# A change to a kernel

A Trainium2 kernel in Tile for eight cores. Each change is traced through the code before it is run; then its result is given, and at the end why.

## The inputs

From the reference program:

~~~python
kernel_name = 'mk_adj_preln_d1_adj_r2_1bcdfb'
_drawn_inputs = setup_float32
def setup_float32(seed: int=0):
    np.random.seed(seed)
    _w = jnp.asarray
    def _rec_inputs():
        import jax
        import jax.numpy as jnp
        _gk = jax.random.key(0)
        x = 7.22e-05 + 1 * jax.random.normal(jax.random.fold_in(_gk, 1), (64, 128, 1024), jnp.float32)
        _a = jax.random.bernoulli(jax.random.fold_in(_gk, 2), 0.015625, (128, 128))
        _a = jnp.logical_or(_a, jnp.swapaxes(_a, -1, -2))
        _a = jnp.logical_or(_a, jnp.eye(128, dtype=bool))
        _af = _a.astype(jnp.float32)
        _af = _af * jax.random.uniform(jax.random.fold_in(_gk, 3), (128, 128), jnp.float32, 0.05, 0.27663)
        adj = _af
        return (x, adj)
    x, adj = _rec_inputs()
    def _L0_gnn_setup():
        import jax, jax.numpy as jnp
        import numpy as np
        N, B, T = (1024, 16, 128)
        key = jax.random.key(0)
        k1, k2, k3, k4 = jax.random.split(key, 4)
        x = jax.random.normal(k1, (B, T, N), dtype=jnp.float32)
        weight = jax.random.normal(k2, (T, T), dtype=jnp.float32) * (1.0 / np.sqrt(T))
        bias = jax.random.normal(k3, (T,), dtype=jnp.float32) * 0.01
        u = jax.random.uniform(k4, (N * N, 2), dtype=jnp.float32, minval=1e-06, maxval=1.0 - 1e-06)
        gumbel = -jnp.log(-jnp.log(u))
        return {'x': x, 'weight': weight, 'bias': bias, 'gumbel': gumbel}
    _L0_gnn_all = _L0_gnn_setup()
    _L0_gnn_in = {k: v for k, v in _L0_gnn_all.items() if k in ('bias', 'gumbel')}
    del _L0_gnn_all
    return {'x': x, 'adj': adj, 'L0_gnn_bias': _L0_gnn_in['bias'], 'L0_gnn_gumbel': _L0_gnn_in['gumbel']}
def setup_float32(seed=0):
    import zlib
    import numpy as np
    out = dict(_drawn_inputs(seed))
    spreads = {}
    factors = {'L0_gnn_bias': 6.086, 'L0_gnn_gumbel': 8.0}
    for name, (base, spread) in spreads.items():
        noise = np.random.default_rng([zlib.crc32(name.encode()), seed]).standard_normal(out[name].shape)
        drawn = base * np.exp(spread * noise) if base else spread * noise
        out[name] = jnp.asarray(drawn.astype(out[name].dtype))
    for name, factor in factors.items():
        out[name] = (out[name] * factor).astype(out[name].dtype)
    return out
def setup_inputs():
    return {k: jnp.asarray(v).astype(jnp.bfloat16) for k, v in setup_float32(0).items()}
~~~

## The kernel

This version passes the check below.

~~~python
import numpy as np
from concourse import mybir, bass
from concourse.libnrt import PhysicalAddress, get_dma_mask_from_physical, logical_to_physical_core_id
F32 = mybir.dt.float32
BF = mybir.dt.bfloat16
OP = mybir.AluOpType
AF = mybir.ActivationFunctionType
GROUPS = [list(range(8))]
BIG = 3.0e38
def input_shard_spec():
    return {"x": (("core_a", "core_b", "hbm"), None, None)}
def routes(arm):
    me = arm.logical % 8
    base = arm.logical - me
    phys = [logical_to_physical_core_id(base + r, arm.node_id_4, trn_type="TRN2") for r in range(8)]
    mask = get_dma_mask_from_physical(phys[me], phys[0])
    return me, PhysicalAddress.from_phys(phys[0], node_id=arm.node_id_4), mask
def kernel(tc, ins, outs):
    nc = tc.nc
    x, w, bias, gum = ins["x"], ins["adj"], ins["L0_gnn_bias"], ins["L0_gnn_gumbel"]
    out = outs[0]
    V, S, G, T = nc.vector, nc.scalar, nc.gpsimd, nc.tensor
    idtab = nc.inline_tensor(np.eye(128, dtype=np.float32))
    pid = nc.partition_id()
    NP = 4
    PW = 1024 // NP
    pcs = [slice(PW * i, PW * i + PW) for i in range(NP)]
    with tc.sbuf_pool(name="sb", bufs=1) as P:
        X = P.tile([128, 8, 1024], BF, name="X")
        RECV = P.tile([128, 7, 8, 1024], BF, name="RECV")
        XW = P.tile([128, 8, 8, 128], BF, name="XW")
        WALL = P.tile([128, 8, 1024], BF, name="WALL")
        XR = P.tile([128, 8, 128], BF, name="XR")
        XNALL = P.tile([128, 8, 128], BF, name="XNALL")
        DB = P.tile([128, 8, 128], BF, name="DB")
        NMALL = RECV[:, 2, :, :]
        H = RECV[:, 6, :, :]
        def scratch(slot, kb, n, dt):
            v = RECV[:, slot - 1, :, :].rearrange("p u n -> p (u n)")[:, 512 * kb:512 * kb + n * (2 if dt is F32 else 1)]
            return v.bitcast(dt) if dt is not BF else v
        early = tc.psum_pool(name="ps", bufs=1)
        PP = early.__enter__()
        n_ps = [0]
        def bank(tag, w=512, bufs=1):
            n_ps[0] += 1
            return PP.tile([128, w], F32, name=f"ps{n_ps[0]}", tag=tag, bufs=bufs)
        def ps():
            return bank("r", 1024, 2)
        Q0, Q1, H1 = slice(0, 256), slice(256, 512), slice(512, 1024)
        chunks = [(Q0, 0, 1), (Q0, 1, 2), (Q0, 2, 4), (Q0, 4, 6), (Q0, 6, 8), (Q1, 0, 2), (Q1, 2, 4), (Q1, 4, 6), (Q1, 6, 8)]
        chunks += [(H1, u, u + 1) for u in range(8)]
        with tc.manual_schedule(), tc.collective(replica_groups=GROUPS, shared_outs=[t[:] for t in (RECV, WALL, XR, XNALL, DB)], sems=3 + NP + 3 + 2 * len(chunks)) as cc:
            s_xr, s_xn, s_d = cc.sems[:3]
            s_n, s_w, s_out = cc.sems[3:3 + NP], cc.sems[3 + NP:6 + NP], cc.sems[6 + NP:]
            wsb = P.tile([128, 128], BF, name="wsb")
            idf = P.tile([128, 128], F32, name="idf")
            bsb = P.tile([128, 1], BF, name="bsb")
            grow = scratch(6, 0, 2048, BF).rearrange("p (j two) -> p j two", two=2)
            gcol = scratch(6, 4, 2048, BF).rearrange("p (c j two) -> p c j two", c=8, two=2)
            g3 = gum[:, :].rearrange("(i j) two -> i j two", j=1024)
            for b in range(8):
                nc.sync.dma_start(out=X[:, b, :], in_=x[b, :, :])
                if b == 1:
                    nc.sync.dma_start(out=idf[:], in_=idtab[:, :])
                    nc.sync.dma_start(out=wsb[:], in_=w[:, :])
            nc.sync.dma_start(out=gcol, in_=g3[:, bass.ds(pid * 128, 128), :].rearrange("(c p) j two -> p c j two", p=128))
            nc.sync.dma_start(out=grow, in_=g3[bass.ds(pid * 128, 128), :, :])
            nc.sync.dma_start(out=bsb[:], in_=bias[:].rearrange("(p a) -> p a", a=1))
            onesb = P.tile([128, 128], BF, name="onesb")
            epst = P.tile([128, 1], F32, name="epst")
            EW = P.tile([128, 256], BF, name="EW")
            negI = P.tile([128, 128], F32, name="negI")
            bsf = P.tile([128, 1], F32, name="bsf")
            idb = EW[:, 0:128]
            EW32 = P.tile([128, 256], BF, name="EW32")
            mhalf = P.tile([128, 1], F32, name="mhalf")
            warm = P.tile([128, 1], F32, name="warm")
            G.memset(epst[:], 1e-5)
            G.memset(mhalf[:], -0.5)
            G.memset(onesb[:], 1.0)
            S.activation(warm[:], epst[:], AF.Sqrt)
            G.tensor_copy(out=EW[:, 0:128], in_=idf[:])
            G.tensor_copy(out=EW[:, 128:256], in_=wsb[:])
            G.tensor_scalar(EW32[:], EW[:], 32.0, None, OP.mult)
            stat = P.tile([128, 8, 8], F32, name="stat")
            bst = P.tile([128, 2, 6], F32, name="bst")
            scr = scratch(4, 8, 1024, BF)
            sc2 = scratch(4, 10, 1024, BF)
            EWB = scratch(4, 4, 2048, BF).rearrange("p (b n) -> p b n", b=8)
            xs_ps = [bank("a0"), bank("a1")]
            st = lambda b, k: stat[:, b, k:k + 1]
            DT_TILES = (7,)
            def stats(b):
                if b in DT_TILES:
                    V.bn_stats(out=bst[:, 0, :], in_=X[:, b, 0:512])
                    V.bn_stats(out=bst[:, 1, :], in_=X[:, b, 512:1024])
                else:
                    V.tensor_scalar(scr, X[:, b, :], 1.0, 0.0, OP.mult, OP.add, accum_out=st(b, 0))
            def stats2(b):
                if b in DT_TILES:
                    V.bn_aggr(out=stat[:, b, 5:7], in_=bst[:])
                    S.activation(st(b, 3), st(b, 6), AF.Sqrt, bias=epst[:], scale=1.0)
                    V.tensor_scalar(st(b, 1), st(b, 5), -1.0, None, OP.mult)
                else:
                    V.tensor_scalar(st(b, 1), st(b, 0), -1.0 / 1024, None, OP.mult)
                    S.activation(sc2, X[:, b, :], AF.Square, bias=st(b, 1), scale=1.0, accum_out=st(b, 2))
                    if b < 6:
                        G.tensor_scalar(st(b, 3), st(b, 2), 1024e-5, None, OP.add)
                        G.tensor_tensor(st(b, 4), st(b, 3), mhalf[:], OP.pow)
                    else:
                        S.activation(st(b, 3), st(b, 2), AF.Sqrt, bias=epst[:], scale=1.0 / 1024)
                    if b == 0:
                        G.tensor_scalar(EWB[:, b, :], EW32[:], st(b, 4), None, OP.mult)
            def relu(b):
                V.tensor_scalar(H[:, b, :], X[:, b, :], st(b, 1), 0.0, OP.add, OP.max)
            def norm(b):
                if b >= 6:
                    V.reciprocal(st(b, 4), st(b, 3))
                if b > 0:
                    V.tensor_scalar(EWB[:, b, :], (EW if b >= 6 else EW32)[:], st(b, 4), None, OP.mult)
                for h in range(2):
                    T.matmul(xs_ps[h][:], lhsT=EWB[:, b, 0:128], rhs=H[:, b, 512 * h:512 * h + 512], start=(b == 0), stop=(b == 7))
            def xw_mm(b):
                xw_ps = ps()
                for c in range(8):
                    T.matmul(xw_ps[:, 128 * c:128 * c + 128], lhsT=H[:, b, 128 * c:128 * c + 128], rhs=EWB[:, b, 128:256], start=True, stop=True)
                return xw_ps
            def xw_evac(b, xw_ps, eng="S"):
                o, i = XW[:, :, b, :], xw_ps[:].rearrange("p (c o) -> p c o", c=8)
                if eng == "S":
                    S.activation(o, i, AF.Copy)
                else:
                    V.tensor_copy(out=o, in_=i)
            xws = {}
            for b in range(8):
                stats(b)
                if b >= 1:
                    relu(b - 1)
                stats2(b)
                if b >= 2:
                    norm(b - 2)
                if b in (4, 5):
                    xws[b - 4] = xw_mm(b - 4)
            relu(7)
            norm(6)
            norm(7)
            xp = P.tile([128, 1024], BF, name="xp")
            V.tensor_copy(out=xp[:, 0:512], in_=xs_ps[0][:])
            S.activation(xp[:, 512:1024], xs_ps[1][:], AF.Copy)
            inc = cc.remote_dma_broadcast_einops(XR[:], xp[:].rearrange("p (s f) -> p s f", s=8), remote_sem=s_xr, rearrange="R p S f -> S p R f")
            cc.wait_inc(s_xr, inc, acquire=[XR[:]])
            Dcol = scratch(5, 0, 1024, F32).rearrange("p (c s) -> p c s", c=8)
            Drow = scratch(5, 8, 1024, F32)
            M = scratch(5, 12, 1024, F32)
            DT = scratch(4, 0, 1024, F32)
            G.tensor_tensor(Drow, grow[:, :, 1], grow[:, :, 0], OP.subtract)
            V.tensor_tensor(Dcol, gcol[:, :, :, 1], gcol[:, :, :, 0], OP.subtract)
            xw_evac(0, xws[0])
            xw_evac(1, xws[1])
            spare = bank("m2")
            def keep_warm(n):
                for k in range(n):
                    T.matmul(spare[:], lhsT=onesb[:], rhs=xp[:, 0:512], start=True, stop=True)
            keep_warm(4)
            xa_ps = bank("m1")
            xaT = xa_ps[:, 0:128]
            for r in range(8):
                T.matmul(xaT, lhsT=XR[:, r, :], rhs=idb, start=(r == 0), stop=(r == 7))
            dt_ps = ps()
            for c in range(8):
                T.transpose(dt_ps[:, 128 * c:128 * c + 128], Dcol[:, c, :], idf[:])
            sq = P.tile([128, 128], BF, name="sq")
            XAT = P.tile([128, 128], BF, name="XAT")
            DG = P.tile([128, 128], BF, name="DG")
            nr = P.tile([128, 4], F32, name="nr")
            S.activation(sq[:], xaT, AF.Square, accum_out=nr[:, 0:1])
            V.tensor_copy(out=XAT[:], in_=xaT)
            S.activation(nr[:, 1:2], nr[:, 0:1], AF.Sqrt)
            V.tensor_scalar(nr[:, 2:3], nr[:, 1:2], 64e-12, None, OP.max)
            V.reciprocal(nr[:, 3:4], nr[:, 2:3])
            V.tensor_scalar(DG[:], idb, nr[:, 3:4], None, OP.mult)
            xnp = xa_ps[:, 256:384]
            T.matmul(xnp, lhsT=XAT[:], rhs=DG[:], start=True, stop=True)
            xws[2] = xw_mm(2)
            keep_warm(4)
            xn = P.tile([128, 128], BF, name="xn")
            V.tensor_copy(out=xn[:], in_=xnp)
            inc = cc.remote_dma_broadcast_einops(XNALL[:], xn[:], remote_sem=s_xn, repeat="R p f -> S p R f")
            cc.wait_inc(s_xn, inc, acquire=[XNALL[:]])
            G.tensor_scalar(negI[:], idf[:], -BIG, None, OP.mult)
            V.tensor_tensor(M, Drow, dt_ps[:], OP.min)
            S.activation(DT, dt_ps[:], AF.Copy)
            xw_evac(2, xws[2])
            V.tensor_tensor(M[:, bass.ds(pid * 128, 128)], M[:, bass.ds(pid * 128, 128)], negI[:], OP.add)
            cos = [bank("a0"), bank("a1")]
            nm = P.tile([128, 1024], BF, name="nm")
            cnt = P.tile([128, NP + 2], F32, name="cnt")
            for h in range(2):
                T.matmul(cos[h][:], lhsT=xn[:], rhs=XNALL[:, 4 * h:4 * h + 4, :], start=True, stop=True)
            xws[3] = xw_mm(3)
            xw_evac(3, xws[3])
            for i, sl in enumerate(pcs):
                V.scalar_tensor_tensor(nm[:, sl], cos[i // 2][:, PW * (i % 2):PW * (i % 2) + PW], 1.0, M[:, sl], OP.mult, OP.is_gt, accum_out=cnt[:, i:i + 1])
                inc = cc.remote_dma_broadcast_einops(NMALL[:, :, sl], nm[:, sl], remote_sem=s_n[i], repeat="R p f -> S p R f")
                cc.wait_inc(s_n[i], inc, acquire=[NMALL[:, :, sl]])
            nmT = P.tile([128, 8, 128], BF, name="nmT")
            tp = bank("m1")
            tpb = tp[:].bitcast(BF)
            for c in range(8):
                T.transpose(tpb[:, 128 * c:128 * c + 128], nm[:, 128 * c:128 * c + 128], idb)
            S.activation(nmT[:].rearrange("p c s -> p (c s)"), tpb, AF.Copy)
            xws[4] = xw_mm(4)
            xw_evac(4, xws[4])
            A = P.tile([128, 1024], BF, name="A")
            AT = P.tile([128, 1024], BF, name="AT")
            NE = P.tile([128, 128], BF, name="NE")
            for t, d in ((AT, DT), (A, Drow)):
                for h in range(2):
                    V.tensor_tensor(t[:, 512 * h:512 * h + 512], cos[h][:], d[:, 512 * h:512 * h + 512], OP.is_gt)
            V.reduce_sum(out=cnt[:, NP:NP + 1], in_=cnt[:, 0:NP], axis=mybir.AxisListType.X)
            V.tensor_scalar(cnt[:, NP + 1:NP + 2], cnt[:, NP:NP + 1], 1.5, -1.0, OP.is_lt, OP.mult)
            V.tensor_scalar(NE[:], idb, cnt[:, NP + 1:NP + 2], 1.0, OP.mult, OP.add)
            for t in (AT, A):
                V.tensor_tensor(t[:, bass.ds(pid * 128, 128)], t[:, bass.ds(pid * 128, 128)], NE[:], OP.mult)
            C2 = P.tile([128, 1024], BF, name="C2")
            W = P.tile([128, 1024], BF, name="W")
            WT = P.tile([128, 1024], BF, name="WT")
            deg = P.tile([128, NP], F32, name="deg")
            c_ps = [bank("m2"), bank("m1")]
            for i, sl in enumerate(pcs):
                cp = c_ps[i % 2][:, PW * (i // 2):PW * (i // 2) + PW]
                for c in range(8):
                    T.matmul(cp, lhsT=nmT[:, c, :], rhs=NMALL[:, c, sl], start=(c == 0), stop=(c == 7))
                S.activation(C2[:, sl], cp, AF.Square)
                V.scalar_tensor_tensor(WT[:, sl], C2[:, sl], 1.0, AT[:, sl], OP.mult, OP.mult, accum_out=deg[:, i:i + 1])
                if i < NP - 1:
                    V.tensor_tensor(W[:, sl], C2[:, sl], A[:, sl], OP.mult)
                    xws[5 + i] = xw_mm(5 + i)
                    if i < 2:
                        xw_evac(5 + i, xws[5 + i])
            dg = P.tile([128, 6], F32, name="dg")
            V.reduce_sum(out=dg[:, 0:1], in_=deg[:], axis=mybir.AxisListType.X)
            V.tensor_scalar(dg[:, 1:2], dg[:, 0:1], 1.0, None, OP.max)
            S.activation(dg[:, 2:3], dg[:, 1:2], AF.Sqrt)
            V.tensor_tensor(W[:, pcs[-1]], C2[:, pcs[-1]], A[:, pcs[-1]], OP.mult)
            V.tensor_scalar(dg[:, 3:4], dg[:, 0:1], 0.0, None, OP.is_gt)
            V.reciprocal(dg[:, 4:5], dg[:, 2:3])
            V.tensor_scalar(dg[:, 5:6], dg[:, 4:5], dg[:, 3:4], None, OP.mult)
            WS = P.tile([128, 1024], BF, name="WS")
            RD = P.tile([128, 128], BF, name="RD")
            dbo = P.tile([128, 128], BF, name="dbo")
            db_ps = bank("m1")
            spare = bank("m2")
            keep_warm(4)
            wsl = [Q0, Q1, H1]
            def send_w(i):
                inc = cc.remote_dma_broadcast_einops(WALL[:, :, wsl[i]], WS[:, wsl[i]], remote_sem=s_w[i], repeat="R p f -> S p R f")
                cc.wait_inc(s_w[i], inc, acquire=[WALL[:, :, wsl[i]]])
            V.tensor_scalar(WS[:, Q0], W[:, Q0], dg[:, 5:6], None, OP.mult)
            send_w(0)
            V.tensor_scalar(RD[:], idb, dg[:, 5:6], None, OP.mult)
            T.matmul(db_ps[:, 0:128], lhsT=onesb[:], rhs=RD[:], start=True, stop=True)
            S.activation(dbo[:], db_ps[:, 0:128], AF.Copy)
            incd = cc.remote_dma_broadcast_einops(DB[:], dbo[:], remote_sem=s_d, repeat="R p f -> S p R f")
            cc.wait_inc(s_d, incd, acquire=[DB[:]])
            V.tensor_scalar(WS[:, Q1], W[:, Q1], dg[:, 5:6], None, OP.mult)
            V.tensor_scalar(WS[:, H1], W[:, H1], dg[:, 5:6], None, OP.mult)
            send_w(1)
            S.activation(bsf[:], bsb[:], AF.Copy)
            xw_evac(7, xws[7])
            keep_warm(8)
            early.__exit__(None, None, None)
            DBf = DB[:].rearrange("p r f -> p (r f)")
            late = tc.psum_pool(name="mps", bufs=8)
            MP = late.__enter__()
            def compute(i):
                sl, ua, ub = chunks[i]
                n = sl.stop - sl.start
                for u in range(ua, ub):
                    mp = MP.tile([128, 512], F32, name=f"mp{u}_{sl.start}", tag="mp")
                    for c in range(8):
                        T.matmul(mp[:, 0:n], lhsT=XW[:, c, u, :], rhs=WALL[:, c, sl], start=(c == 0), stop=(c == 7))
                    tmp = P.tile([128, 512], BF, name=f"tmp{u}_{sl.start}", tag="tmp", bufs=4)
                    V.tensor_tensor(tmp[:, 0:n], mp[:, 0:n], DBf[:, sl], OP.mult)
                    V.scalar_tensor_tensor(X[:, u, sl], tmp[:, 0:n], bsf[:], X[:, u, sl], OP.add, OP.add)
            def deliver(ids):
                for arm in tc.SwitchCoreId([mybir.EngineType.Pool], n=512):
                    me, pa, mask = routes(arm)
                    for i in ids:
                        sl, ua, ub = chunks[i]
                        for k in range(2):
                            cs = s_out[2 * i + k]
                            if me == 0:
                                if k == 0:
                                    cc.wait_inc(cs, 48 * (ub - ua), acquire=[RECV[:, 0:3, ua:ub, sl]])
                                else:
                                    cc.wait_inc(cs, 32 * (ub - ua), acquire=[RECV[:, 3:7, ua:ub, sl]])
                            elif (me >= 4) == (k == 1):
                                for u in range(ua, ub):
                                    cc.remote_dma_fused([bass.RemoteDMATransfer(dma_engine_mask=mask, srcs=[X[:, u, sl]], dsts=[bass.Dst(RECV[:, me - 1, u, sl], rid=pa.rid, pnc=pa.pnc, write_sem=cs.sem)])])
            compute(0)
            compute(1)
            deliver([0, 1])
            send_w(2)
            for i in range(2, len(chunks)):
                compute(i)
            deliver(range(2, len(chunks)))
            late.__exit__(None, None, None)
        with tc.If(pid == 0):
            o4 = out[:, :, :].rearrange("(r b) o d -> o r b d", r=8)
            for sl, ua, ub in chunks:
                for u in range(ua, ub):
                    nc.sync.dma_start(out=o4[:, 0, u, sl], in_=X[:, u, sl])
                for ra, rb in ((1, 4), (4, 8)):
                    for u in range(ua, ub):
                        nc.sync.dma_start(out=o4[:, ra:rb, u, sl], in_=RECV[:, ra - 1:rb - 1, u, sl])
~~~

## The check

Each version is built for the chip and then run in the instruction-level simulator with its race detector on. The run must end, and the outputs must be finite and agree with the reference within bounds. A version can fail by a data race, a semaphore race, a deadlock, NaN or inf, wrong values, a read of memory that it has not written, or a refusal by the build. The simulator fills memory that was never written with NaN and refuses most reads of bytes that still belong to an earlier tile. Tile gives a tile its slot at its first write; tiles of one tag take their slots in the order in which the code first writes them, while other ready work may be reordered; a deadlock over slots is found when the kernel is built. The race detector takes semaphore waits and drains, with what follows from them, as order. Queue order serves between TensorE's matmuls and transposes, except in the row-tile case below; on another engine it does not order a compute instruction's write after an earlier compute instruction's read, whatever the distance. It also counts as data races, when nothing orders them, two engines on one PSUM bank and 32-partition quadrant, reads included; two matmuls from different row tiles of one tiling mode into one bank and quadrant; and two Pool instructions in which different Q7 cores both read or both write the same 16 partitions, the cores being counted from each operand's start partition. A wait on an engine's compute instruction covers its earlier compute instructions. Most reads of SBUF or PSUM bytes last written under another tensor's name are refused, padding included.

## Change 1, to the kernel above

~~~diff
--- before.py
+++ after.py
@@ -22,9 +22,8 @@
     V, S, G, T = nc.vector, nc.scalar, nc.gpsimd, nc.tensor
     idtab = nc.inline_tensor(np.eye(128, dtype=np.float32))
     pid = nc.partition_id()
-    NP = 4
-    PW = 1024 // NP
-    pcs = [slice(PW * i, PW * i + PW) for i in range(NP)]
+    pcs = [slice(0, 256), slice(256, 512), slice(512, 768), slice(768, 896), slice(896, 1024)]
+    NP = len(pcs)
     with tc.sbuf_pool(name="sb", bufs=1) as P:
         X = P.tile([128, 8, 1024], BF, name="X")
         RECV = P.tile([128, 7, 8, 1024], BF, name="RECV")
@@ -33,8 +32,10 @@
         XR = P.tile([128, 8, 128], BF, name="XR")
         XNALL = P.tile([128, 8, 128], BF, name="XNALL")
         DB = P.tile([128, 8, 128], BF, name="DB")
+        DALL = P.tile([128, 8], F32, name="DALL")
         NMALL = RECV[:, 2, :, :]
-        H = RECV[:, 6, :, :]
+        HX = P.tile([128, 3, 1024], BF, name="HX")
+        H = [RECV[:, 6, b, :] for b in range(5)] + [HX[:, b, :] for b in range(3)]
         def scratch(slot, kb, n, dt):
             v = RECV[:, slot - 1, :, :].rearrange("p u n -> p (u n)")[:, 512 * kb:512 * kb + n * (2 if dt is F32 else 1)]
             return v.bitcast(dt) if dt is not BF else v
@@ -47,11 +48,10 @@
         def ps():
             return bank("r", 1024, 2)
         Q0, Q1, H1 = slice(0, 256), slice(256, 512), slice(512, 1024)
-        chunks = [(Q0, 0, 1), (Q0, 1, 2), (Q0, 2, 4), (Q0, 4, 6), (Q0, 6, 8), (Q1, 0, 2), (Q1, 2, 4), (Q1, 4, 6), (Q1, 6, 8)]
-        chunks += [(H1, u, u + 1) for u in range(8)]
-        with tc.manual_schedule(), tc.collective(replica_groups=GROUPS, shared_outs=[t[:] for t in (RECV, WALL, XR, XNALL, DB)], sems=3 + NP + 3 + 2 * len(chunks)) as cc:
-            s_xr, s_xn, s_d = cc.sems[:3]
-            s_n, s_w, s_out = cc.sems[3:3 + NP], cc.sems[3 + NP:6 + NP], cc.sems[6 + NP:]
+        chunks = [(q, u) for q in (Q0, Q1, H1) for u in range(8)]
+        with tc.manual_schedule(), tc.collective(replica_groups=GROUPS, shared_outs=[t[:] for t in (RECV, WALL, XR, XNALL, DB, DALL)], sems=4 + NP + 4 + 2 * len(chunks)) as cc:
+            s_xr, s_xn, s_d, s_da = cc.sems[:4]
+            s_n, s_w, s_out = cc.sems[4:4 + NP], cc.sems[4 + NP:8 + NP], cc.sems[8 + NP:]
             wsb = P.tile([128, 128], BF, name="wsb")
             idf = P.tile([128, 128], F32, name="idf")
             bsb = P.tile([128, 1], BF, name="bsb")
@@ -83,10 +83,12 @@
             G.tensor_copy(out=EW[:, 128:256], in_=wsb[:])
             G.tensor_scalar(EW32[:], EW[:], 32.0, None, OP.mult)
             stat = P.tile([128, 8, 8], F32, name="stat")
+            SS = P.tile([128, 8], F32, name="SS")
+            RS = P.tile([128, 8], F32, name="RS")
             bst = P.tile([128, 2, 6], F32, name="bst")
             scr = scratch(4, 8, 1024, BF)
             sc2 = scratch(4, 10, 1024, BF)
-            EWB = scratch(4, 4, 2048, BF).rearrange("p (b n) -> p b n", b=8)
+            EWB = P.tile([128, 8, 256], BF, name="EWB")
             xs_ps = [bank("a0"), bank("a1")]
             st = lambda b, k: stat[:, b, k:k + 1]
             DT_TILES = (7,)
@@ -103,27 +105,28 @@
                     V.tensor_scalar(st(b, 1), st(b, 5), -1.0, None, OP.mult)
                 else:
                     V.tensor_scalar(st(b, 1), st(b, 0), -1.0 / 1024, None, OP.mult)
-                    S.activation(sc2, X[:, b, :], AF.Square, bias=st(b, 1), scale=1.0, accum_out=st(b, 2))
-                    if b < 6:
-                        G.tensor_scalar(st(b, 3), st(b, 2), 1024e-5, None, OP.add)
-                        G.tensor_tensor(st(b, 4), st(b, 3), mhalf[:], OP.pow)
-                    else:
-                        S.activation(st(b, 3), st(b, 2), AF.Sqrt, bias=epst[:], scale=1.0 / 1024)
-                    if b == 0:
-                        G.tensor_scalar(EWB[:, b, :], EW32[:], st(b, 4), None, OP.mult)
+                    S.activation(sc2, X[:, b, :], AF.Square, bias=st(b, 1), scale=1.0, accum_out=SS[:, b:b + 1])
+                    if b == 6:
+                        S.activation(st(b, 3), SS[:, b:b + 1], AF.Sqrt, bias=epst[:], scale=1.0 / 1024)
+                    elif b % 2:
+                        G.tensor_scalar(RS[:, b - 1:b + 1], SS[:, b - 1:b + 1], 1024e-5, None, OP.add)
+                        G.tensor_tensor(RS[:, b - 1:b + 1], RS[:, b - 1:b + 1], mhalf[:].to_broadcast([128, 2]), OP.pow)
+                        for k in (b - 1, b):
+                            G.tensor_scalar(EWB[:, k, 0:128], EW32[:, 0:128], RS[:, k:k + 1], None, OP.mult)
+                        for k in {3: (0, 1), 5: (2, 3, 4, 5)}.get(b, ()):
+                            G.tensor_scalar(EWB[:, k, 128:256], EW32[:, 128:256], RS[:, k:k + 1], None, OP.mult)
             def relu(b):
-                V.tensor_scalar(H[:, b, :], X[:, b, :], st(b, 1), 0.0, OP.add, OP.max)
+                V.tensor_scalar(H[b], X[:, b, :], st(b, 1), 0.0, OP.add, OP.max)
             def norm(b):
                 if b >= 6:
                     V.reciprocal(st(b, 4), st(b, 3))
-                if b > 0:
-                    V.tensor_scalar(EWB[:, b, :], (EW if b >= 6 else EW32)[:], st(b, 4), None, OP.mult)
+                    V.tensor_scalar(EWB[:, b, :], EW[:], st(b, 4), None, OP.mult)
                 for h in range(2):
-                    T.matmul(xs_ps[h][:], lhsT=EWB[:, b, 0:128], rhs=H[:, b, 512 * h:512 * h + 512], start=(b == 0), stop=(b == 7))
+                    T.matmul(xs_ps[h][:], lhsT=EWB[:, b, 0:128], rhs=H[b][:, 512 * h:512 * h + 512], start=(b == 0), stop=(b == 7))
             def xw_mm(b):
                 xw_ps = ps()
                 for c in range(8):
-                    T.matmul(xw_ps[:, 128 * c:128 * c + 128], lhsT=H[:, b, 128 * c:128 * c + 128], rhs=EWB[:, b, 128:256], start=True, stop=True)
+                    T.matmul(xw_ps[:, 128 * c:128 * c + 128], lhsT=H[b][:, 128 * c:128 * c + 128], rhs=EWB[:, b, 128:256], start=True, stop=True)
                 return xw_ps
             def xw_evac(b, xw_ps, eng="S"):
                 o, i = XW[:, :, b, :], xw_ps[:].rearrange("p (c o) -> p c o", c=8)
@@ -137,11 +140,17 @@
                 if b >= 1:
                     relu(b - 1)
                 stats2(b)
-                if b >= 2:
-                    norm(b - 2)
-                if b in (4, 5):
-                    xws[b - 4] = xw_mm(b - 4)
+                if b == 3:
+                    norm(0)
+                    norm(1)
+                elif b == 5:
+                    norm(2)
+                    norm(3)
+                    xws[0] = xw_mm(0)
+                    xws[1] = xw_mm(1)
             relu(7)
+            norm(4)
+            norm(5)
             norm(6)
             norm(7)
             xp = P.tile([128, 1024], BF, name="xp")
@@ -200,7 +209,7 @@
             xws[3] = xw_mm(3)
             xw_evac(3, xws[3])
             for i, sl in enumerate(pcs):
-                V.scalar_tensor_tensor(nm[:, sl], cos[i // 2][:, PW * (i % 2):PW * (i % 2) + PW], 1.0, M[:, sl], OP.mult, OP.is_gt, accum_out=cnt[:, i:i + 1])
+                V.scalar_tensor_tensor(nm[:, sl], cos[sl.start // 512][:, sl.start % 512:(sl.stop - 1) % 512 + 1], 1.0, M[:, sl], OP.mult, OP.is_gt, accum_out=cnt[:, i:i + 1])
                 inc = cc.remote_dma_broadcast_einops(NMALL[:, :, sl], nm[:, sl], remote_sem=s_n[i], repeat="R p f -> S p R f")
                 cc.wait_inc(s_n[i], inc, acquire=[NMALL[:, :, sl]])
             nmT = P.tile([128, 8, 128], BF, name="nmT")
@@ -227,90 +236,90 @@
             WT = P.tile([128, 1024], BF, name="WT")
             deg = P.tile([128, NP], F32, name="deg")
             c_ps = [bank("m2"), bank("m1")]
+            def send_w(i, sl):
+                inc = cc.remote_dma_broadcast_einops(WALL[:, :, sl], W[:, sl], remote_sem=s_w[i], repeat="R p f -> S p R f")
+                cc.wait_inc(s_w[i], inc, acquire=[WALL[:, :, sl]])
+            dg = P.tile([128, 6], F32, name="dg")
             for i, sl in enumerate(pcs):
-                cp = c_ps[i % 2][:, PW * (i // 2):PW * (i // 2) + PW]
+                n = sl.stop - sl.start
+                o = (0, 0, 256, 256, 384)[i]
+                cp = c_ps[(0, 1, 0, 1, 1)[i]][:, o:o + n]
                 for c in range(8):
                     T.matmul(cp, lhsT=nmT[:, c, :], rhs=NMALL[:, c, sl], start=(c == 0), stop=(c == 7))
                 S.activation(C2[:, sl], cp, AF.Square)
                 V.scalar_tensor_tensor(WT[:, sl], C2[:, sl], 1.0, AT[:, sl], OP.mult, OP.mult, accum_out=deg[:, i:i + 1])
                 if i < NP - 1:
                     V.tensor_tensor(W[:, sl], C2[:, sl], A[:, sl], OP.mult)
-                    xws[5 + i] = xw_mm(5 + i)
-                    if i < 2:
-                        xw_evac(5 + i, xws[5 + i])
-            dg = P.tile([128, 6], F32, name="dg")
-            V.reduce_sum(out=dg[:, 0:1], in_=deg[:], axis=mybir.AxisListType.X)
-            V.tensor_scalar(dg[:, 1:2], dg[:, 0:1], 1.0, None, OP.max)
-            S.activation(dg[:, 2:3], dg[:, 1:2], AF.Sqrt)
+                if i < 2:
+                    send_w(i, sl)
+                if i == NP - 2:
+                    V.reduce_sum(out=dg[:, 0:1], in_=deg[:, 0:NP - 1], axis=mybir.AxisListType.X)
+            V.tensor_scalar(dg[:, 1:2], deg[:, NP - 1:NP], dg[:, 0:1], 1.0, OP.add, OP.max)
+            V.tensor_scalar(dg[:, 2:3], deg[:, NP - 1:NP], dg[:, 0:1], 0.0, OP.add, OP.is_gt)
+            V.reciprocal(dg[:, 3:4], dg[:, 1:2])
+            S.activation(dg[:, 4:5], dg[:, 3:4], AF.Sqrt, scale=dg[:, 2:3])
             V.tensor_tensor(W[:, pcs[-1]], C2[:, pcs[-1]], A[:, pcs[-1]], OP.mult)
-            V.tensor_scalar(dg[:, 3:4], dg[:, 0:1], 0.0, None, OP.is_gt)
-            V.reciprocal(dg[:, 4:5], dg[:, 2:3])
-            V.tensor_scalar(dg[:, 5:6], dg[:, 4:5], dg[:, 3:4], None, OP.mult)
-            WS = P.tile([128, 1024], BF, name="WS")
+            inca = cc.remote_dma_broadcast_einops(DALL[:].rearrange("p (r f) -> p r f", f=1), dg[:, 4:5], remote_sem=s_da, repeat="R p f -> S p R f")
+            cc.wait_inc(s_da, inca, acquire=[DALL[:]])
             RD = P.tile([128, 128], BF, name="RD")
             dbo = P.tile([128, 128], BF, name="dbo")
             db_ps = bank("m1")
-            spare = bank("m2")
-            keep_warm(4)
-            wsl = [Q0, Q1, H1]
-            def send_w(i):
-                inc = cc.remote_dma_broadcast_einops(WALL[:, :, wsl[i]], WS[:, wsl[i]], remote_sem=s_w[i], repeat="R p f -> S p R f")
-                cc.wait_inc(s_w[i], inc, acquire=[WALL[:, :, wsl[i]]])
-            V.tensor_scalar(WS[:, Q0], W[:, Q0], dg[:, 5:6], None, OP.mult)
-            send_w(0)
-            V.tensor_scalar(RD[:], idb, dg[:, 5:6], None, OP.mult)
+            V.tensor_scalar(RD[:], idb, dg[:, 4:5], None, OP.mult)
+            xws[5] = xw_mm(5)
             T.matmul(db_ps[:, 0:128], lhsT=onesb[:], rhs=RD[:], start=True, stop=True)
             S.activation(dbo[:], db_ps[:, 0:128], AF.Copy)
             incd = cc.remote_dma_broadcast_einops(DB[:], dbo[:], remote_sem=s_d, repeat="R p f -> S p R f")
             cc.wait_inc(s_d, incd, acquire=[DB[:]])
-            V.tensor_scalar(WS[:, Q1], W[:, Q1], dg[:, 5:6], None, OP.mult)
-            V.tensor_scalar(WS[:, H1], W[:, H1], dg[:, 5:6], None, OP.mult)
-            send_w(1)
+            send_w(2, slice(512, 768))
+            send_w(3, slice(768, 1024))
             S.activation(bsf[:], bsb[:], AF.Copy)
+            xws[6] = xw_mm(6)
+            xw_evac(5, xws[5])
+            def scale_w(sl, c, eng):
+                if eng == "S":
+                    S.activation(WALL[:, c, sl], WALL[:, c, sl], AF.Copy, scale=DALL[:, c:c + 1])
+                else:
+                    V.tensor_scalar(WALL[:, c, sl], WALL[:, c, sl], DALL[:, c:c + 1], None, OP.mult)
+            for c in range(8):
+                scale_w(Q0, c, "S" if c % 3 == 1 else "V")
+            xws[7] = xw_mm(7)
+            xw_evac(6, xws[6])
             xw_evac(7, xws[7])
-            keep_warm(8)
+            for c in range(8):
+                scale_w(Q1, c, "S")
+            for c in range(8):
+                scale_w(H1, c, "S")
             early.__exit__(None, None, None)
             DBf = DB[:].rearrange("p r f -> p (r f)")
             late = tc.psum_pool(name="mps", bufs=8)
             MP = late.__enter__()
             def compute(i):
-                sl, ua, ub = chunks[i]
+                sl, u = chunks[i]
                 n = sl.stop - sl.start
-                for u in range(ua, ub):
-                    mp = MP.tile([128, 512], F32, name=f"mp{u}_{sl.start}", tag="mp")
-                    for c in range(8):
-                        T.matmul(mp[:, 0:n], lhsT=XW[:, c, u, :], rhs=WALL[:, c, sl], start=(c == 0), stop=(c == 7))
-                    tmp = P.tile([128, 512], BF, name=f"tmp{u}_{sl.start}", tag="tmp", bufs=4)
-                    V.tensor_tensor(tmp[:, 0:n], mp[:, 0:n], DBf[:, sl], OP.mult)
-                    V.scalar_tensor_tensor(X[:, u, sl], tmp[:, 0:n], bsf[:], X[:, u, sl], OP.add, OP.add)
-            def deliver(ids):
-                for arm in tc.SwitchCoreId([mybir.EngineType.Pool], n=512):
-                    me, pa, mask = routes(arm)
-                    for i in ids:
-                        sl, ua, ub = chunks[i]
-                        for k in range(2):
-                            cs = s_out[2 * i + k]
-                            if me == 0:
-                                if k == 0:
-                                    cc.wait_inc(cs, 48 * (ub - ua), acquire=[RECV[:, 0:3, ua:ub, sl]])
-                                else:
-                                    cc.wait_inc(cs, 32 * (ub - ua), acquire=[RECV[:, 3:7, ua:ub, sl]])
-                            elif (me >= 4) == (k == 1):
-                                for u in range(ua, ub):
-                                    cc.remote_dma_fused([bass.RemoteDMATransfer(dma_engine_mask=mask, srcs=[X[:, u, sl]], dsts=[bass.Dst(RECV[:, me - 1, u, sl], rid=pa.rid, pnc=pa.pnc, write_sem=cs.sem)])])
-            compute(0)
-            compute(1)
-            deliver([0, 1])
-            send_w(2)
-            for i in range(2, len(chunks)):
+                mp = MP.tile([128, 512], F32, name=f"mp{u}_{sl.start}", tag="mp")
+                for c in range(8):
+                    T.matmul(mp[:, 0:n], lhsT=XW[:, c, u, :], rhs=WALL[:, c, sl], start=(c == 0), stop=(c == 7))
+                tmp = P.tile([128, 512], BF, name=f"tmp{u}_{sl.start}", tag="tmp", bufs=4)
+                V.tensor_tensor(tmp[:, 0:n], mp[:, 0:n], DBf[:, sl], OP.mult)
+                V.scalar_tensor_tensor(X[:, u, sl], tmp[:, 0:n], bsf[:], X[:, u, sl], OP.add, OP.add)
+            for i in range(len(chunks)):
                 compute(i)
-            deliver(range(2, len(chunks)))
+            for arm in tc.SwitchCoreId([mybir.EngineType.Pool], n=512):
+                me, pa, mask = routes(arm)
+                for i, (sl, u) in enumerate(chunks):
+                    for k in range(2):
+                        cs = s_out[2 * i + k]
+                        if me == 0:
+                            if k == 0:
+                                cc.wait_inc(cs, 48, acquire=[RECV[:, 0:3, u, sl]])
+                            else:
+                                cc.wait_inc(cs, 32, acquire=[RECV[:, 3:7, u, sl]])
+                        elif (me >= 4) == (k == 1):
+                            cc.remote_dma_fused([bass.RemoteDMATransfer(dma_engine_mask=mask, srcs=[X[:, u, sl]], dsts=[bass.Dst(RECV[:, me - 1, u, sl], rid=pa.rid, pnc=pa.pnc, write_sem=cs.sem)])])
             late.__exit__(None, None, None)
         with tc.If(pid == 0):
             o4 = out[:, :, :].rearrange("(r b) o d -> o r b d", r=8)
-            for sl, ua, ub in chunks:
-                for u in range(ua, ub):
-                    nc.sync.dma_start(out=o4[:, 0, u, sl], in_=X[:, u, sl])
+            for sl, u in chunks:
+                nc.sync.dma_start(out=o4[:, 0, u, sl], in_=X[:, u, sl])
                 for ra, rb in ((1, 4), (4, 8)):
-                    for u in range(ua, ub):
-                        nc.sync.dma_start(out=o4[:, ra:rb, u, sl], in_=RECV[:, ra - 1:rb - 1, u, sl])
+                    nc.sync.dma_start(out=o4[:, ra:rb, u, sl], in_=RECV[:, ra - 1:rb - 1, u, sl])
~~~

### Trace

1. Hunks in order.
 - `pcs` becomes five pieces (256, 256, 256, 128, 128) and `NP` is 5.
 - New `DALL` (shared, [128,8] F32) and `HX`. `H` becomes a list: b 0..4 in `RECV[:, 6]`, b 5..7 in `HX`.
 - `chunks` becomes 24 pairs. The semaphores are cut as 4, NP, 4, 48.
 - New `SS` and `RS`; `EWB` becomes its own tile.
 - `stats2` handles rstd in pairs on Pool. `norm` and `xw_mm` are regrouped.
 - The `nm` pieces index `cos` by `sl.start`.
 - The C2 loop places `cp` by table, sends unscaled `W`, and splits the degree sum.
 - New `dg` formula, `DALL` broadcast, moved `xw_mm(5..7)`, in-place `scale_w` on `WALL`. `WS` and the late `keep_warm` calls go.
 - One `SwitchCoreId` replaces two `deliver` calls.

2. Space. X 16 KiB, RECV 112, XW 16, WALL 16, XR, XNALL and DB 6 give 166. HX 6 and EWB 4 give 176. xp, nm, nmT, A, AT, C2, W, WT add 16, giving 192. The 128-column tiles come to about 4.25 and `tmp` 4, giving about 200.3. Small statistics tiles add under 1. The Trainium skill's SBUF page gives about 208 KiB usable, so more than 5 KiB remains.

3. Semaphores. With NP = 5, `cc.sems[:4]`, `[4:9]`, `[9:13]`, `[13:]` leave 48 of 61 for `s_out`, and the last index used is 2*23+1 = 47. Each `s_n[i]`, `s_w[i]`, `s_da` has one broadcast and one wait. No count is shared.

4. Statistics. Are `SS` columns read unwritten? At b=1, `SS[:, 0:2]` has both columns from the Square of b=0 and b=1. At b=3 it is 2:4, at b=5 it is 4:6. b=6 reads its own column; b=7 takes the `DT_TILES` branch. `RS` is (SS+1024e-5)^-0.5, matched by `EW32`; b=6,7 use `EW` with a true reciprocal standard deviation. The `mhalf` broadcast is a step-0 read of a written tile, SBUF only, so Pool may read it. The values agree with the old ones.

5. Is each `EWB` half written before its matmul? Columns 0:128: k=0,1 at b=1, k=2,3 at b=3, k=4,5 at b=5. `norm(0)`, `norm(1)` come at b=3, `norm(2)`, `norm(3)` at b=5, the rest after `relu(7)`. Columns 128:256: k=0,1 at b=3, k=2..5 at b=5, and `xw_mm(0)` follows at b=5. k=6,7 are written whole by VectorE in `norm`. Accumulation order stays 0..7, with start at 0 and stop at 7.

6. PSUM tag "r" has two slots of two banks. Written order: xws0, xws1, dt, xws2, xws3, xws4, xws5, xws6, xws7. dt needs `xw_evac(0)`, issued before it; xws2 needs `xw_evac(1)`, before it; xws3 needs `M` and `DT` to have read dt, both before it. xws4 needs evac 2, xws5 needs evac 3, xws6 needs evac 4, all earlier. xws7 needs evac 5, whose line stands just before `xws[7] = xw_mm(7)`. No slot cycle appears. All eight evacuations remain, so `XW` is fully written.

7. `cp` placement: i=0 m2 0:256, i=1 m1 0:256, i=2 m2 256:512, i=3 m1 256:384, i=4 m1 384:512. Can the start of i=4 disturb i=3? The group of i=3 has stopped, and clearing changes bits, not data. Can ScalarE read i=3 while TensorE writes i=4 in bank m1? It is one tile, and same-bank pairs of two engines within one tensor are serialized by the framework. The columns are disjoint and none leaves its bank. `db_ps` takes m1 after the last Square. For `cos`, piece 3 is cos[1] 256:384 and piece 4 is cos[1] 384:512; (1023 % 512)+1 = 512. Correct.

8. Degree. At i=3 (`NP - 2`) the reduction reads `deg[:, 0:4]`, all written. Then `dg1 = max(deg4+dg0, 1)`, `dg2 = (deg4+dg0 > 0)`, and `dg4 = sqrt(dg2/dg1)`. For degree 0 this is sqrt(0) = 0; otherwise it is 1/sqrt(max(deg,1)), as before. The per-partition scale operand is a form the ScalarE page of the Trainium skill describes. No zero divisor arises.

9. Scaling. `WALL[:, c]` holds the rows of core c and `DALL[:, c]` that core's row factors, so the product equals the old `WS`, with W and the product each rounded to BF as before. Q0 uses ScalarE for c=1,4,7 and VectorE for the rest; Q1 and H1 use ScalarE for all eight. Input and output patterns are identical. `W[:, 768:896]` comes at i=3 and `W[:, 896:1024]` before `send_w(3, slice(768, 1024))`. Every `WALL` column is covered.

10. Do peers overwrite core 0's `RECV` too early? A peer's first delivery needs its `compute(0)`, which needs scaled `WALL` and so `DALL` from core 0. Core 0 sends `dg[:, 4:5]` after its last `deg`, hence after the i=4 matmul. The TensorE page says matmuls complete in program order, so `xw_mm(4)`, the last reader of `RECV[:, 6]`, and all `NMALL` reads are done. `xw_mm(5..7)` come later, but they read `HX[:, 0..2]` and `EWB`, both outside `RECV`. `DT`, `Drow` and `M` are read by VectorE for `nm`, `A` and `AT` before `WT`. The early `send_w(0)` writes only the dedicated `WALL`; it alone cannot start a delivery. This closes through `DALL`.

11. Pool waits. Order on all cores: send and wait for W0, W1, DALL, DB, W2, W3. Each send precedes its own wait and depends only on earlier broadcasts. No Pool compute stands behind these waits, so no circle forms.

12. Delivery counts. The old waits were 48 and 32 times `(ub - ua)`; each chunk now has one u, giving 48 and 32. Three senders give 48. The 32 for four senders is 8 each, set by the unchanged `mask`, so it scales with u and stays consistent. Each non-zero core sends 24 transfers in exactly one k. `X[:, u, sl]` is written by `compute` before the switch, and the output loop reads each chunk after its acquire.

13. Remaining doubt: the builder must accept a one-element F32 broadcast for `DALL`, `AF.Copy` with a pointer scale, and `to_broadcast`. Nothing printed forbids any of them. The riskiest new access is the peers' write to `RECV[:, 6]` while `xw_mm(6..7)` are pending, closed by `H = [...] + [HX[:, b, :] for b in range(3)]` with the `DALL` dependency. The forecast is that this version passes.

Verdict before the run: it passes the check (chance of passing: 80 in 100).

### Result

The version passed the check.

## Why change 1 passed

A near version failed with a data race:

~~~text
concourse.bass_interp.WorkerRaceCondition: Worker process crashed during simulation: 1 (exit code 1)
Worker 1 raised bass_rust.RaceCondition: Multi-core race on RECV_106: prior op issued by core 0, current op issued by core 7 (detected on core 0)
WRITE(RECV_106) without proper synchronization with prior op READ(RECV_106) which is core 0 PE instruction #273, but this WRITE is only synchronized with core 0 PE instructions through #272.
Prior Instruction I-14952 :  PE Ldweights in=[dt.bfloat16@RECV_106_set+55296:[[57344, 128], [1, 128]]] tile_size=(128, 128) tile_position=(0, 0)  layer=timed_kernel
[cut]
~~~

From that version to this one:

~~~diff
--- before.py
+++ after.py
@@ -35,5 +35,6 @@
         DALL = P.tile([128, 8], F32, name="DALL")
         NMALL = RECV[:, 2, :, :]
-        H = RECV[:, 6, :, :]
+        HX = P.tile([128, 3, 1024], BF, name="HX")
+        H = [RECV[:, 6, b, :] for b in range(5)] + [HX[:, b, :] for b in range(3)]
         def scratch(slot, kb, n, dt):
             v = RECV[:, slot - 1, :, :].rearrange("p u n -> p (u n)")[:, 512 * kb:512 * kb + n * (2 if dt is F32 else 1)]
@@ -88,5 +89,5 @@
             scr = scratch(4, 8, 1024, BF)
             sc2 = scratch(4, 10, 1024, BF)
-            EWB = scratch(4, 4, 2048, BF).rearrange("p (b n) -> p b n", b=8)
+            EWB = P.tile([128, 8, 256], BF, name="EWB")
             xs_ps = [bank("a0"), bank("a1")]
             st = lambda b, k: stat[:, b, k:k + 1]
@@ -116,5 +117,5 @@
                             G.tensor_scalar(EWB[:, k, 128:256], EW32[:, 128:256], RS[:, k:k + 1], None, OP.mult)
             def relu(b):
-                V.tensor_scalar(H[:, b, :], X[:, b, :], st(b, 1), 0.0, OP.add, OP.max)
+                V.tensor_scalar(H[b], X[:, b, :], st(b, 1), 0.0, OP.add, OP.max)
             def norm(b):
                 if b >= 6:
@@ -122,9 +123,9 @@
                     V.tensor_scalar(EWB[:, b, :], EW[:], st(b, 4), None, OP.mult)
                 for h in range(2):
-                    T.matmul(xs_ps[h][:], lhsT=EWB[:, b, 0:128], rhs=H[:, b, 512 * h:512 * h + 512], start=(b == 0), stop=(b == 7))
+                    T.matmul(xs_ps[h][:], lhsT=EWB[:, b, 0:128], rhs=H[b][:, 512 * h:512 * h + 512], start=(b == 0), stop=(b == 7))
             def xw_mm(b):
                 xw_ps = ps()
                 for c in range(8):
-                    T.matmul(xw_ps[:, 128 * c:128 * c + 128], lhsT=H[:, b, 128 * c:128 * c + 128], rhs=EWB[:, b, 128:256], start=True, stop=True)
+                    T.matmul(xw_ps[:, 128 * c:128 * c + 128], lhsT=H[b][:, 128 * c:128 * c + 128], rhs=EWB[:, b, 128:256], start=True, stop=True)
                 return xw_ps
             def xw_evac(b, xw_ps, eng="S"):
~~~

The weak place is slot 6 of `RECV`. It holds relu outputs that `xw_mm` reads, and core 7 later delivers its result there through `RECV[:, me - 1, u, sl]`. Change 1 moves `xw_mm(5)`, `xw_mm(6)` and `xw_mm(7)` after the degree chain. Core 7 may deliver once its own `compute` has run. That needs core 0's factor `dg[:, 4:5]` (through `DALL`), core 0's `dbo` (through `DB`) and its W pieces.

All of these derive from core 0's TensorE work no later than `T.matmul(db_ps[:, 0:128], ...)`, which stands after `xw_mm(5)`. Nothing core 0 sends depends on `xw_mm(6)` or `xw_mm(7)`. The line `H = [RECV[:, 6, b, :] for b in range(5)] + [HX[:, b, :] for b in range(3)]` takes b 5 to 7 out of the shared buffer. `xw_mm(4)`, the last reader of slot 6, precedes the C2 matmuls that produce `deg`, and matmuls complete in program order.

The near version kept `H = RECV[:, 6, :, :]` and kept `EWB` in `scratch(4, 4, 2048, BF)`, which lies in `RECV[:, 3]`. Its message names a PE `Ldweights` on core 0 reading `RECV_106` at +55296. With a row of 57344 elements that is slot 6, b 6, column 0: the first stationary load of `xw_mm(6)`. Core 7's write was ordered only through the instruction before it. The deciding rule, that a peer's write needs an ordering after the read, comes from the message.

The trace in hindsight. The forecast was right. Step 10 decided it: it moves the late reads to `HX` and `EWB` and orders the slot 6 reads before `dg[:, 4:5]`.

False: step 11, where it takes the waits for steps that Pool executes ("send and wait for W0, W1, DALL, DB, W2, W3", "No Pool compute stands behind these waits, so no circle forms"). The order of the sends is right. `cc.wait_inc` by default executes nothing and holds no engine; later users of the acquired buffer wait. There is still no cycle, since each broadcast depends on earlier results.

Step 12's "8 each" is the old 32 over four senders, and the count holds. Step 6's list of slot conditions stands: evacuation 5 is needed by xws7, and evacuations 6 and 7 free slots for no later tile of tag "r". Its "just before" is inexact: `xw_evac(5, xws[5])` stands before `xws[7] = xw_mm(7)`, but the Q0 calls of `scale_w` stand between them.

The doubts of step 13 about the `DALL` broadcast, pointer scale and `to_broadcast` are settled for build and simulator; chip not run.

To carry over. When matmuls that read a buffer peers later write are moved later in a multi-core kernel, find the last value the peers need from this core and check that every such read comes before it or reads memory that no peer writes.
